# A change to a kernel

A Trainium2 kernel in raw Bass. Each change is traced through the code before it is run; then its result is given, and at the end why.

## The inputs

The reference program's inputs, by name, type and shape:

~~~text
x: float32 [128, 32, 128]
ctx_1024: float32 [128, 257, 128]
mask_BxS2_bk0: bool [128, 257]
mask_Bx1x1xS2_if1: int32 [128, 1, 1, 257]
L0_xattn_g1: float32 [128]
L0_xattn_b1: float32 [128]
L0_xattn_g2: float32 [128]
L0_xattn_b2: float32 [128]
L0_xattn_Wq: float32 [128, 1024]
L0_xattn_Wkv: float32 [128, 2048]
L0_xattn_Wout: float32 [1024, 128]
L0_attn_W_in: float32 [128, 128]
L0_attn_b_in: float32 [128]
L0_attn_W_gate: float32 [128, 128]
L0_attn_b_gate: float32 [128]
L0_attn_forget_lambda: float32 [128]
L0_ffn_w_gate: float32 [384, 128]
L0_ffn_w_up: float32 [384, 128]
L0_ffn_w_down: float32 [128, 384]
L1_xattn_W_q: float32 [128, 128]
L1_xattn_b_q: float32 [128]
L1_xattn_W_k: float32 [128, 128]
L1_xattn_b_k: float32 [128]
L1_xattn_W_v: float32 [128, 128]
L1_xattn_b_v: float32 [128]
L1_xattn_W_o: float32 [128, 128]
L1_xattn_b_o: float32 [128]
L1_attn_W_qkv: float32 [128, 384]
L1_attn_b_qkv: float32 [384]
L1_attn_W_proj: float32 [128, 128]
L1_attn_b_proj: float32 [128]
L1_ffn_gate_w: float32 [16, 128]
L1_ffn_w_gate_up: float32 [16, 128, 128]
L1_ffn_w_down: float32 [16, 64, 128]
L1_ffn_shared_w_gate: float32 [352, 128]
L1_ffn_shared_w_up: float32 [352, 128]
L1_ffn_shared_w_down: float32 [128, 352]
L1_ffn_shared_gate_w: float32 [1, 128]
~~~

## The kernel

This version passes the check below. Parts that the changes do not touch are left out, as marked.

~~~python
from contextlib import ExitStack
import numpy as np
import concourse.bass as bass
from concourse import mybir
F32 = mybir.dt.float32
BF16 = mybir.dt.bfloat16
F32R = mybir.dt.float32r
U8 = mybir.dt.uint8
I32 = mybir.dt.int32
ALU = mybir.AluOpType
ACT = mybir.ActivationFunctionType
AX = mybir.AxisListType
ds = bass.ds
P = 128
B, L, D = 128, 32, 128
N_CTX = 257
TOK = B * L
TILES = TOK // P
# ... lines 19 to 24 left out
GROUPS = 4
# ... lines 26 to 28 left out
KEY_STEP = P // L
KEY_TILES = 3
# ... lines 31 to 39 left out
E_N, E_FF = 16, 64
# ... lines 41 to 43 left out
HI, LO = 0, 1
PASSES = ((LO, HI), (HI, LO), (HI, HI))
# ... lines 46 to 101 left out
def layer_norm_T(k, name, yT):
    nc = k.nc
    with ExitStack() as stack:
# ... lines 105 to 107 left out
        z_ready, turned, copied = k.sem(f"{name}_z_ready"), k.sem(f"{name}_turned"), k.sem(f"{name}_copied")
        with nc.Block() as block:
            @block.vector
            def _(dve):
                with dve.Fori(0, CHUNKS // 4) as g:
                    for i in range(4):
# ... lines 114 to 119 left out
                        last.then_inc(z_ready, 1)
            @block.tensor
            def _(pe):
                pe.sem_inc(turned, 2)
                with pe.Fori(0, CHUNKS // 4) as g:
                    for i in range(4):
                        c, u = g * 4 + i, i % 2
                        pe.wait_ge(z_ready, c + 1)
# ... lines 128 to 132 left out
            def _(act):
                act.sem_inc(copied, 2)
                with act.Fori(0, CHUNKS // 4) as g:
                    for i in range(4):
                        c, u = g * 4 + i, i % 2
                        act.wait_ge(turned, c + 3)
                        nc.scalar.activation(yT[:, ds(c * CH, CH)], bank[u][:], ACT.Copy).then_inc(copied, 1)
                act.wait_ge(copied, CHUNKS + 2)
def key_order(cols, kt):
    return cols.rearrange("p (j t c) -> p t c j", j=KEY_STEP, t=2)[:, kt]
def setup(k, io):
# ... lines 144 to 160 left out
    k.ctx_tail = sb("ctx_tail", [B, D])
# ... lines 162 to 176 left out
    with ExitStack() as stack:
# ... lines 178 to 186 left out
        m0, m1 = tb("m0", [B, N_CTX], U8), tb("m1", [B, N_CTX], I32)
        m0b, m1b = tb("m0b", [B, N_CTX], BF16), tb("m1b", [B, N_CTX], BF16)
# ... lines 189 to 195 left out
        stats_ready = k.sem("x_stats_ready")
# ... lines 197 to 199 left out
        loads = [
# ... lines 201 to 205 left out
            (k.ctx_tail[:], io["ctx_1024"][:, N_CTX - 1, :]),
# ... lines 207 to 211 left out
            (m0[:], io["mask_BxS2_bk0"].bitcast(U8).rearrange("(b s) -> b s", b=B)), (m1[:], io["mask_Bx1x1xS2_if1"].rearrange("b o u s -> b (o u s)")),
# ... lines 213 to 260 left out
        with nc.Block() as block:
# ... lines 262 to 289 left out
            def _(dve):
                dve.wait_ge(x_loaded, 16)
                with dve.Fori(0, TILES // 4) as g:
                    for j in range(4):
                        last = tile_stats(k, g * 4 + j)
                    last.then_inc(stats_ready, 1)
                dve.wait_ge(stats_ready, TILES // 4)
# ... lines 297 to 323 left out
            def _(act):
                for dst, src in first[0::2]:
                    act.dma_start(dst, src).then_inc(first_loaded, 16)
                for n in range(len(groups)):
                    act.wait_ge(turned, n + 1)
                    nc.scalar.activation(*filled(n), ACT.Copy).then_inc(copied, 1)
# ... lines 330 to 352 left out
def wait(eng, sem, count):
    if not isinstance(count, int) or count > 0:
        eng.wait_ge(sem, count)
# ... lines 356 to 368 stand in the diff
def xattn0_inputs(k, io, stack):
    nc = k.nc
    k.latT = stack.enter_context(nc.sbuf_tensor("latT", [P, TOK], F32))
    k.tailT = stack.enter_context(nc.sbuf_tensor("tailT", [P, B], F32))
    with ExitStack() as st:
# ... lines 374 to 379 left out
        scaled, affine_ready, stored = k.sem("lat_scaled"), k.sem("lat_affine_ready"), [k.sem(f"lat_stored{u}") for u in range(2)]
        tail_z, tail_scaled, tail_turned, tail_stored = (k.sem(f"ctx_tail_{n}") for n in ("z", "scaled", "turned", "stored"))
# ... lines 382 to 384 left out
        with nc.Block() as block:
            @block.vector
            def _(dve):
                nc.vector.tensor_scalar(tail[:, 0, :], k.ctx_tail[:], mean[:, TILES:TILES + 1], rstd[:, TILES:TILES + 1],
                                        ALU.subtract, ALU.mult).then_inc(tail_z, 1)
                with dve.Fori(0, CHUNKS // 2) as g:
                    c = g * 2
                    for u in range(2):
# ... lines 393 to 400 left out
                        nc.vector.tensor_tensor(lat[:, u], z2[:, u], spread(k.g2), ALU.mult).then_inc(scaled, 1)
# ... lines 402 to 405 left out
            def _(pool):
# ... lines 407 to 410 left out
                with pool.Fori(0, CHUNKS // 2) as g:
                    c = g * 2
                    for u in range(2):
                        pool.wait_ge(scaled, c + (u + 1))
                        nc.gpsimd.tensor_tensor(lat[:, u], lat[:, u], spread(k.b2), ALU.add).then_inc(affine_ready, 1)
            @block.tensor
            def _(pe):
                pe.sem_inc(turned, 2)
                with pe.Fori(0, CHUNKS // 2) as g:
# ... lines 420 to 429 left out
            def _(act):
                act.sem_inc(copied, 2)
                with act.Fori(0, CHUNKS // 2) as g:
# ... lines 433 to 439 left out
            def _(sp):
                for u in range(2):
                    sp.sem_inc(stored[u], 16)
                with sp.Fori(0, CHUNKS // 2) as g:
# ... lines 444 to 450 left out
def xattn0(k, io):
    nc = k.nc
    with ExitStack() as stack:
# ... lines 454 to 457 left out
        raw = sb("a_raw", [P, 4, 2, D])
        stats, mv = sb("a_stats", [P, 2, 2, 6]), sb("a_mv", [P, 2, 2, 2])
        var, rstd = sb("a_var", [P, 2, 2]), sb("a_rstd", [P, 2, 2])
        xn = sb("a_xn", [P, 8, 2, D])
        tail = sb("a_tail", [P, 8, D])
        xnT = sb("a_xnT", [P, 2, 8, even(KEYS0)], F32R)
        kept = sb("a_kept", [P, 2, BPT, N_CTX], BF16)
# ... lines 465 to 469 left out
        blocks = sb("a_blocks", [P, 2, KEY_STEP, KEY_TILES * P + 2 * L])
        probT = sb("a_probT", [P, 2, 4, KEY_TILES * P + 2 * L])
# ... lines 472 to 477 left out
        raw_loaded = [sem(f"a_raw_loaded{j}") for j in range(4)]
        kept_loaded = [sem(f"a_kept_loaded{u}") for u in range(2)]
        tail_loaded = [sem(f"a_tail_loaded{u}") for u in range(2)]
        stats_ready, mv_ready, var_ready, rstd_ready = sem("a_stats_ready"), sem("a_mv_ready"), sem("a_var_ready"), sem("a_rstd_ready")
        z_ready, scaled, xn_ready = sem("a_z_ready"), sem("a_scaled"), sem("a_xn_ready")
        xnT_hi, xnT_ready, keys_hi, keys_ready = (sem(f"a_{n}") for n in ("xnT_hi", "xnT_ready", "tile_keys_hi", "tile_keys_ready"))
        q_ready, q_hi, q_copied = sem("a_q_ready"), sem("a_q_hi"), sem("a_q_copied")
        scored, masked, exped, rinv_ready, prob_ready = (sem(f"a_{n}") for n in ("scored", "masked", "exped", "rinv_ready", "prob_ready"))
        blocks_ready = sem("a_blocks_ready")
        probT_loaded = [sem(f"a_probT_loaded{u}") for u in range(2)]
# ... lines 488 to 504 stand in the diff
            ahead, hg = quarter(j % 4)
            return qT[:, half, (j // 4 + ahead) % 2, :, 4 * hg:4 * hg + 4, :].rearrange("p b h l -> p h b l")
# ... lines 507 to 536 stand in the diff
                        sp.dma_start(tail[0:P:KEY_STEP, rows, :], k.lat_dram[ds((t + 2) * P, P), :].rearrange(
# ... lines 538 to 550 stand in the diff
                nc.gpsimd.memset(prob[:, :, :, KEYS0:], 0.0)
                nc.gpsimd.memset(blocks[:], 0.0)
                for half in (HI, LO):
                    nc.gpsimd.tensor_copy(xnT[:, half, :, KEYS0:], k.zero[:].unsqueeze(1).broadcast_to([P, 8, even(KEYS0) - KEYS0]))
                nc.gpsimd.memset(bias[:, :, 2 * P:2 * P + L], 0.0).then_inc(zeroed, 1)
# ... lines 556 to 578 stand in the diff
                        wait(pool, masked, (t + 1) * BPT * GROUPS)
                        lat = k.latT[:, ds((t + 2) * P, P)].rearrange("p (b l) -> p b l", l=L)
                        last = k.tailT[:, ds((t + 2) * BPT, BPT)].unsqueeze(2)
                        lat_half, last_half = ((lambda half, r=r: xnT[:, half, slots, r]) for r in (slice(2 * P, 2 * P + L), slice(KEYS0 - 1, KEYS0)))
                        nc.gpsimd.tensor_copy(lat_half(HI), lat)
                        nc.gpsimd.tensor_copy(last_half(HI), last).then_inc(keys_hi, 1)
                        wait_apart(k, pool, keys_hi, t + 3)
                        nc.gpsimd.tensor_tensor(lat_half(LO), lat, lat_half(HI), ALU.subtract)
                        nc.gpsimd.tensor_tensor(last_half(LO), last, last_half(HI), ALU.subtract)
                        wait_apart(k, pool, kept_loaded[u], (g + 2) * 16)
# ... lines 589 to 595 stand in the diff
                    s, n, par = g * 8 + j, (j + 3) % 8, (j + 1) % 2
                    if n % 4 == 0 and grp == 0:
                        dve.wait_ge(keys_ready, tile_of(g, j, 3) + 1)
                    wait_apart(k, dve, scored, s * 4 + (13 + grp))
                    nc.vector.tensor_tensor_reduce(
                        out=neg[:, grp, :], in0=score_ps[grp][:, 0:KEYS0], in1=bias[:, n, :], scale=-DH0 ** -0.5,
# ... lines 602 to 613 stand in the diff
                                            prob[:, n, :, 0:2 * P].rearrange("p g (r t c) -> p g r t c", t=2, c=L))
                        last = nc.vector.transpose(blocks[:, n, 0:2, 2 * P:3 * P].rearrange("p r (g l) -> p g r l", l=L),
                                                   prob[:, n, :, 2 * P:2 * P + 2 * L].rearrange("p g (r c) -> p g r c", c=L))
                    last.then_inc(blocks_ready, 1)
                def step(g, j):
                    s, t, u, b = g * 8 + j, tile_of(g, j), j // 4, j % 4
# ... lines 620 to 637 stand in the diff
                    if live(g, j, 4 * quarter(b)[0] - b):
                        dve.wait_ge(q_hi, (t + quarter(b)[0]) * 4 + (quarter(b)[1] + 1))
                        nc.vector.tensor_tensor(q_half(g, j, LO), q_ps[:].rearrange("p (h b l) -> p h b l", h=4, l=L),
                                                q_half(g, j, HI), ALU.subtract).then_inc(q_copied, 1)
                    if live(g, j, 3):
                        par = (j + 1) % 2
                        dve.wait_ge(exped, s * 4 + 16)
                        nc.vector.reciprocal(rinv[:, par, :], rsum[:, par, :]).then_inc(rinv_ready, 1)
# ... lines 646 to 649 left out
                    if live(g, j, 4):
                        dve.wait_ge(xnT_hi, s + 5)
                        nc.vector.tensor_tensor(ctx_cols(j, LO), carried_ctx(j), ctx_cols(j, HI), ALU.subtract).then_inc(xnT_ready, 1)
                    if b == 0 and live(g, j, -1):
# ... lines 654 to 660 stand in the diff
                def exp(g, j, grp):
                    s, par = g * 8 + j, (j + 1) % 2
                    act.wait_ge(masked, s * 4 + (13 + grp))
                    nc.scalar.activation(prob[:, par, grp, 0:KEYS0], neg[:, grp, :], ACT.Exp, bias=nmax[:, par, grp:grp + 1],
                                         scale=-1.0, accum_out=rsum[:, par, grp:grp + 1]).then_inc(exped, 1)
                def normalise(g, j):
                    act.wait_ge(rinv_ready, g * 8 + j + 3)
                    for grp in range(GROUPS):
                        part = prob[:, j % 2, grp, 0:KEYS0]
                        last = nc.scalar.activation(part, part, ACT.Copy, scale=rinv[:, j % 2, grp:grp + 1])
                    last.then_inc(prob_ready, 1)
                def copy_out(g, j):
                    s, b = g * 8 + j - 1, (j - 1) % 4
                    act.wait_ge(out_ready, s + 1)
                    if b == 0:
                        wait(act, proj_ready, tile_of(g, j, -1))
                    nc.scalar.activation(oT[:, :, b * L:(b + 1) * L].rearrange("p (f h) l -> p f h l", f=2),
# ... lines 678 to 683 stand in the diff
                        normalise(g, j)
                    if live(g, j, 3):
                        for grp in range(GROUPS):
                            exp(g, j, grp)
                    ahead, hg = quarter(b)
                    if live(g, j, 4 * ahead - b):
# ... lines 690 to 699 stand in the diff
                    s, n, un, bn = g * 8 + j, (j + 3) % 8, (j + 3) // 4 % 2, (j + 3) % 4
                    if grp == 0:
                        pe.wait_ge(xnT_ready, s + 4)
# ... lines 703 to 710 left out
                def values(g, j, kt):
                    s, u = g * 8 + j, j % 2
                    if kt == 0:
                        pe.wait_ge(probT_loaded[u], probT_loads(g, j))
                        wait(pe, oT_ready, s)
                    for half in range(2):
                        nc.tensor.matmul(out_ps[:, half, 0:2 * P], xn[:, j, kt, :], probs(u, kt, half),
                                         start=(kt == 0), stop=False)
                def tail_values(g, j):
# ... lines 720 to 724 left out
                    last.then_inc(out_ready, 1)
# ... lines 726 to 733 left out
                def step(g, j):
# ... lines 735 to 747 left out
                        last.then_inc(proj_ready, 1)
                    if here:
                        values(g, j, 0)
# ... lines 751 to 757 stand in the diff
    with ExitStack() as stack:
        sb = lambda name, shape: stack.enter_context(nc.sbuf_tensor(name, shape, F32))
        psum = lambda name: stack.enter_context(nc.psum_tensor(name, [P, CH], F32))
# ... lines 761 to 765 left out
        z_ready, ln_turned, ln_copied = sem("r_ln_z_ready"), sem("r_ln_turned"), sem("r_ln_copied")
# ... lines 767 to 773 left out
        with nc.Block() as block:
            @block.tensor
            def _(pe):
# ... lines 777 to 782 left out
                for c in range(CHUNKS):
                    pe.wait_ge(z_ready, c + 1)
# ... lines 785 to 792 left out
            def _(act):
# ... lines 794 to 800 left out
                for c in range(CHUNKS):
                    act.wait_ge(ln_turned, c + 1)
                    nc.scalar.activation(yT[:, c * CH:(c + 1) * CH], ln_ps[c % 2][:], ACT.Copy).then_inc(ln_copied, 1)
# ... lines 804 to 811 left out
            def _(dve):
                size, e, q, q2, t, rate = (sp_[:, j:j + 1] for j in range(6))
                nc.vector.scalar_tensor_tensor(size, k.lam, -1.0, k.lam, ALU.mult, ALU.max).then_inc(chain, 1)
                for c in range(CHUNKS):
# ... lines 816 to 820 left out
                    last.then_inc(z_ready, 1)
# ... lines 822 to 843 left out
        with nc.Block() as block:
            @block.gpsimd
            def _(pool):
                nc.gpsimd.memset(one[:], 1.0).then_inc(one_ready, 1)
                pool.sem_inc(rooted, 2)
                with pool.Fori(0, CHUNKS // 2) as g:
# ... lines 850 to 858 left out
            def _(act):
                act.wait_ge(one_ready, 1)
                with act.Fori(0, CHUNKS // 2) as g:
# ... lines 862 to 869 left out
            def _(dve):
# ... lines 871 to 900 left out
                with dve.Fori(0, CHUNKS // 2) as g:
# ... lines 902 to 904 left out
            def _(pe):
                pe.sem_inc(turned, 2)
                with pe.Fori(0, CHUNKS // 2) as g:
# ... lines 908 to 914 left out
def tensor_scale(k, name, stack, maxima, factor=None):
# ... lines 916 to 919 left out
    with ExitStack() as st:
        rows = st.enter_context(nc.sbuf_tensor(f"{name}_rows", [P, n, P], F32))
        rows_ps = st.enter_context(nc.psum_tensor(f"{name}_rows_ps", [P, CH], F32))
        with nc.Block() as block:
            @block.vector
            def _(dve):
# ... lines 926 to 931 left out
                scaled = 3
                if factor is not None:
                    nc.vector.tensor_scalar(q[:, 1], q[:, 1], factor, None, ALU.mult).then_inc(chain, 1)
                    scaled = 4
                    dve.wait_ge(chain, scaled)
                nc.vector.tensor_scalar(q[:, 2], q[:, 1], 1.0 / QMAX, 1e-12, ALU.mult, ALU.max).then_inc(chain, 1)
                dve.wait_ge(chain, scaled + 1)
                nc.vector.reciprocal(q[:, 3], q[:, 2]).then_inc(chain, 1)
                dve.wait_ge(chain, scaled + 2)
                if factor is not None:
                    nc.vector.tensor_scalar(q[:, 3], q[:, 3], factor, None, ALU.mult).then_inc(chain, 1)
                    dve.wait_ge(chain, scaled + 3)
# ... lines 944 to 950 left out
def ffn0(k, io):
    nc = k.nc
    with ExitStack() as stack:
# ... lines 954 to 957 left out
        up, gate = sb("f_up", [P, FB0, TOK]), sb("f_gate", [P, FB0, TOK])
# ... lines 959 to 964 left out
        with ExitStack() as st:
# ... lines 966 to 968 left out
            up_ps, gate_ps = ([st.enter_context(nc.psum_tensor(f"f_{n}{j}", [P, CH], F32)) for j in range(FB0)] for n in ("up", "gate"))
            scaled, y_ready, y_hi, y_lo, w_hi, w_lo = (sem(f"f_{n}") for n in ("y_scaled", "y_ready", "y_hi", "y_lo", "w_hi", "w_lo"))
            done = {"up": sem("f_up_done"), "gate": sem("f_gate_done")}
            copied = {"up": sem("f_up_copied"), "gate": sem("f_gate_copied")}
            maxed = {"up": sem("f_up_maxed"), "gate": sem("f_gate_maxed")}
            sides = (("up", up, up_ps, w_up), ("gate", gate, gate_ps, w_gate))
            with nc.Block() as block:
                @block.scalar
                def _(act):
                    def scale(c):
                        cols = ds(c * CH, CH)
                        nc.scalar.activation(yT[:, cols], yT[:, cols], ACT.Identity, bias=k.rne[:], scale=inv).then_inc(scaled, 1)
                    scale(0)
                    for w, whole in weights:
                        nc.scalar.activation(w[:, HI], whole[:], ACT.Copy).then_inc(w_hi, 1)
                    scale(1)
                    act.sem_inc(copied["gate"], FB0)
                    act.sem_inc(copied["up"], FB0)
                    def upper_half(c):
                        wait_apart(k, act, y_ready, c + 1)
                        nc.scalar.activation(y[:, HI, ds(c * CH, CH)], yT[:, ds(c * CH, CH)], ACT.Copy).then_inc(y_hi, 1)
                    def chunk(c, more):
                        if more:
                            upper_half(c + 1)
                        for n, t, ps, w in sides:
                            for j in range(FB0):
                                act.wait_ge(done[n], c * FB0 + (j + 1))
                                nc.scalar.activation(t[:, j, ds(c * CH, CH)], ps[j][:], ACT.Copy).then_inc(copied[n], 1)
                    upper_half(0)
                    with act.Fori(2, CHUNKS) as c:
                        scale(c)
                    with act.Fori(0, CHUNKS - 1) as c:
# ... lines 1001 to 1005 left out
                def _(dve):
                    def quantise(c):
                        cols = ds(c * CH, CH)
                        dve.wait_ge(scaled, c + 1)
# ... lines 1010 to 1018 left out
                    for n, (w, whole) in enumerate(weights):
                        dve.wait_ge(w_hi, n + 1)
                        nc.vector.tensor_tensor(w[:, LO], whole[:], w[:, HI], ALU.subtract).then_inc(w_lo, 1)
                    quantise(1)
                    with dve.Fori(0, CHUNKS - 2) as c:
# ... lines 1024 to 1029 left out
                def _(pool):
                    with pool.Fori(0, CHUNKS) as c:
                        cols = ds(c * CH, CH)
                        wait_apart(k, pool, y_hi, c + 1)
                        nc.gpsimd.tensor_tensor(y[:, LO, cols], yT[:, cols], y[:, HI, cols], ALU.subtract).then_inc(y_lo, 1)
                @block.tensor
                def _(pe):
                    pe.wait_ge(w_lo, 2)
                    with pe.Fori(0, CHUNKS) as c:
# ... lines 1039 to 1053 left out
        with nc.Block() as block:
            @block.scalar
            def _(act):
# ... lines 1057 to 1068 left out
                with act.Fori(1, ITEMS // 3 - 1) as g:
# ... lines 1070 to 1074 left out
            def _(pool):
                with pool.Fori(0, ITEMS) as n:
# ... lines 1077 to 1080 left out
            def _(dve):
# ... lines 1082 to 1098 left out
                with dve.Fori(1, ITEMS // 3 - 1) as g:
# ... lines 1100 to 1108 left out
        with nc.Block() as block:
            @block.scalar
            def _(act):
                with act.Fori(0, ITEMS // 2) as g:
# ... lines 1113 to 1118 left out
            def _(pool):
                with pool.Fori(0, ITEMS // 2) as g:
# ... lines 1121 to 1126 left out
            def _(dve):
# ... lines 1128 to 1138 left out
                with dve.Fori(0, ITEMS // 2 - 1) as g:
# ... lines 1140 to 1150 left out
        with nc.Block() as block:
            @block.scalar
            def _(act):
# ... lines 1154 to 1156 left out
                def two_chunks(c, more):
                    for u in range(2):
# ... lines 1159 to 1162 left out
                        nc.scalar.activation(part[:, u, 0:CH], down_ps[u][:], ACT.Copy).then_inc(down_copied, 1)
# ... lines 1164 to 1167 left out
                with act.Fori(0, CHUNKS // 2 - 1) as g:
# ... lines 1169 to 1171 left out
            def _(dve):
# ... lines 1173 to 1190 left out
                with dve.Fori(0, CHUNKS // 2 - 1) as g:
# ... lines 1192 to 1195 left out
            def _(pe):
# ... lines 1197 to 1203 left out
                with pe.Fori(0, CHUNKS // 2) as g:
# ... lines 1205 to 1213 left out
def xattn1(k, io):
    nc = k.nc
    sem = k.sem
    with ExitStack() as stack:
        sb = lambda name, shape, dt=F32: stack.enter_context(nc.sbuf_tensor(name, shape, dt))
        q_all = sb("b_q", [P, TOK])
        tailT = sb("b_tailT", [P, B])
        with ExitStack() as st:
# ... lines 1222 to 1225 left out
            z_ready, ln_turned, ln_copied = sem("b_ln_z_ready"), sem("b_ln_turned"), sem("b_ln_copied")
            tail, v_tail = (st.enter_context(nc.sbuf_tensor(n, [B, D], F32)) for n in ("b_tail", "b_v_tail"))
# ... lines 1228 to 1232 left out
            with nc.Block() as block:
                @block.sync
                def _(sp):
                    sp.dma_start(tail[:], io["ctx_1024"][:, N_CTX - 1, :]).then_inc(tail_loaded, 16)
# ... lines 1237 to 1240 left out
                def _(pe):
# ... lines 1242 to 1245 left out
                    for c in range(CHUNKS):
                        pe.wait_ge(z_ready, c + 1)
# ... lines 1248 to 1260 left out
                def _(act):
# ... lines 1262 to 1264 left out
                    for c in range(CHUNKS):
                        act.wait_ge(ln_turned, c + 1)
                        nc.scalar.activation(yT[:, c * CH:(c + 1) * CH], ln_ps[c % 2][:], ACT.Copy).then_inc(ln_copied, 1)
# ... lines 1268 to 1272 left out
                def _(dve):
                    for c in range(CHUNKS):
# ... lines 1275 to 1279 left out
                        last.then_inc(z_ready, 1)
# ... lines 1281 to 1284 left out
        raw = sb("b_raw", [P, 8, 2, D])
# ... lines 1286 to 1297 left out
        probT = sb("b_probT", [P, 2, CH])
# ... lines 1299 to 1307 left out
        raw_loaded = [sem(f"b_raw_loaded{j}") for j in range(8)]
# ... lines 1309 to 1313 left out
        out_ready, weight_ready, last_ready, own_ready, sum_ready, oT_ready, proj_ready, x_added = (
            sem(f"b_{n}") for n in ("out_ready", "weight_ready", "last_ready", "own_ready", "sum_ready", "oT_ready",
                                    "proj_ready", "x_added"))
        x_stats_ready, biased = sem("b_x_stats_ready"), sem("b_biased")
        LEAD, LAG = 5, 2
        def tile_of(g, j, ahead=0):
            return g * 2 + (j + ahead) // 4
        def upto(g, s, n):
            return min(s + n, B) if isinstance(g, int) else s + n
        with nc.Block() as block:
            @block.sync
            def _(sp):
                def load_raw(g, j):
                    sp.dma_start(raw[:, j % 8], io["ctx_1024"][ds(g * 8 + j, 1), 0:2 * P, :].rearrange(
                        "b (t p) d -> p (b t) d", p=P)).then_inc(raw_loaded[j % 8], 16)
                def load_kept(t, u):
                    sp.dma_start(kept[:, u], k.keep1[ds(t * BPT, BPT), :].unsqueeze(0).broadcast_to([P, BPT, N_CTX]))\
                        .then_inc(kept_loaded[u], 16)
# ... lines 1332 to 1334 left out
                def step(g, j):
                    s, t, u, b = g * 8 + j, tile_of(g, j), j // 4, j % 4
                    if live(g, j, 8):
                        wait(sp, in_turned, s + 1)
                        load_raw(g + 1, j)
                    if b == 1 and live(g, j, 8):
                        wait(sp, k_ready, (t + 1) * BPT)
                        wait(sp, keys_ready, t + 1)
                        load_kept(t + 2, u)
# ... lines 1344 to 1346 left out
                load_kept(0, 0)
                for j in range(3):
                    load_raw(0, j)
                run_steps(sp, step, LEAD)
            @block.gpsimd
            def _(pool):
                def step(g, j):
# ... lines 1354 to 1363 left out
                    if live(g, j, 1):
                        n, par = (j + 1) % 4, (j + 1) % 2
# ... lines 1366 to 1368 left out
                        wait(pool, out_ready, s)
                        nc.gpsimd.tensor_tensor(last_part[:, par].rearrange("p (g f) -> p g f", g=GROUPS),
# ... lines 1371 to 1373 left out
                        nc.gpsimd.tensor_tensor(weight[:, par].rearrange("p (g f) -> p g f", g=GROUPS),
# ... lines 1375 to 1384 left out
                run_steps(pool, step, LEAD)
            @block.vector
            def _(dve):
                def mask(g, j, grp):
                    s, n, par = g * 8 + j, (j + 2) % 8, j % 2
# ... lines 1390 to 1393 left out
                    nc.vector.tensor_tensor_reduce(
                        out=neg[:, par, grp, :], in0=score_ps[grp][:, 0:N_CTX], in1=bias[:, n, :], scale=-DH1 ** -0.5,
                        scalar=3.4e38, op0=ALU.add, op1=ALU.min, accum_out=nmax[:, par, grp:grp + 1]).then_inc(masked, 1)
                def step(g, j):
                    s, t, u, b = g * 8 + j, tile_of(g, j), j // 4, j % 4
                    if live(g, j, 0):
                        dve.wait_ge(turned[0], s + 1)
                        nc.vector.tensor_copy(probT[:, 0, :], turn_ps[0][:]).then_inc(probT_ready[0], 1)
# ... lines 1402 to 1429 left out
                    if live(g, j, 0):
                        dve.wait_ge(out_ready, s + 1)
# ... lines 1432 to 1436 left out
                run_steps(dve, step, LEAD, LAG + 1)
                dve.wait_ge(x_stats_ready, TILES)
            @block.scalar
            def _(act):
                def exp(g, j, grp):
                    s, n, par = g * 8 + j, (j + 2) % 4, j % 2
                    act.wait_ge(masked, s * 4 + (9 + grp))
                    nc.scalar.activation(prob[:, n, grp, :], neg[:, par, grp, :], ACT.Exp, bias=nmax[:, par, grp:grp + 1],
                                         scale=-1.0, accum_out=rsum[:, n, grp:grp + 1]).then_inc(exped, 1)
                def step(g, j):
                    s, t, u, b = g * 8 + j, tile_of(g, j), j // 4, j % 4
                    if live(g, j, 0):
                        act.wait_ge(turned[1], s + 1)
                        nc.scalar.activation(probT[:, 1, :], turn_ps[1][:], ACT.Copy).then_inc(probT_ready[1], 1)
                    if live(g, j, 4) or live(g, j, 0):
# ... lines 1452 to 1454 left out
                        nc.scalar.activation(turned_in[:, (j + 4) % 8, first:end], in_ps[:, first:end], ACT.Copy).then_inc(in_copied, 1)
# ... lines 1456 to 1460 left out
                    if live(g, j, 3):
                        act.wait_ge(v_done, s + 4)
                        nc.scalar.activation(v[:, (j + 3) % 8], turn_ps[1][:, 0:2 * P].rearrange("p (t d) -> p t d", d=D), ACT.Copy)\
# ... lines 1464 to 1471 left out
                run_steps(act, step, LEAD, LAG)
            @block.tensor
            def _(pe):
# ... lines 1475 to 1484 left out
                def turn(g, j, kt):
                    for grp in range(GROUPS):
                        last = nc.tensor.transpose(turn_ps[kt][:, grp * P:(grp + 1) * P],
                                                   prob[:, j % 4, grp, kt * P:(kt + 1) * P], k.ident[:])
                    last.then_inc(turned[kt], 1)
                def values(g, j, kt):
                    s = g * 8 + j
                    pe.wait_ge(probT_ready[kt], s + 1)
                    for grp in range(GROUPS):
                        rows = slice(grp * 32, grp * 32 + 32)
                        last = nc.tensor.matmul(out_ps[rows, 0:P], v[:, j, kt, rows], probT[:, kt, grp * P:(grp + 1) * P],
                                                start=False, stop=(kt == 1), skip_group_check=True)
                    return last
                def step(g, j):
# ... lines 1499 to 1506 left out
                    if here or ahead:
# ... lines 1508 to 1511 left out
                        if ahead:
                            n = (j + 4) % 8
                            pe.wait_ge(raw_loaded[n], (g + (j + 4) // 8 + 1) * 16)
                            for kt in range(2):
# ... lines 1516 to 1540 left out
                    if here:
# ... lines 1542 to 1547 left out
                        values(g, j, 1).then_inc(out_ready, 1)
# ... lines 1549 to 1559 left out
def attn1(k, io):
# ... lines 1561 to 1563 left out
    with ExitStack() as stack:
# ... lines 1565 to 1573 left out
        probT, out, oT = sb("s_probT", [P, GROUPS, P]), sb("s_out", [P, 2, D]), sb("s_oT", [P, P])
# ... lines 1575 to 1577 left out
        rows_ready, z_ready, y_turned, y_ready, qk_done, q_ready, keys_ready, spread_pool, spread_act, v_done, v_ready, biased = (
            sem(f"s_{n}") for n in ("rows_ready", "z_ready", "y_turned", "y_ready", "qk_done", "q_ready", "keys_ready", "spread_pool",
# ... lines 1580 to 1582 left out
        out_done, out_ready, out_turned, oT_ready, proj_done, x_added = (
            sem(f"s_{n}") for n in ("out_done", "out_ready", "out_turned", "oT_ready", "proj_done", "x_added"))
        x_stats_ready = sem("s_x_stats_ready")
        LEAD, LAG = 5, 2
        row_wide = lambda a, n: a.unsqueeze(2).broadcast_to([P, H, n])
        with nc.Block() as block:
            @block.gpsimd
            def _(pool):
                def step(g, u):
# ... lines 1592 to 1601 left out
                    if live_tile(g, u, 4):
                        xt = k.x[:, ds((t + 4) * D, D)]
                        wait(pool, z_ready, t + 5)
# ... lines 1605 to 1607 left out
            def _(dve):
                def step(g, u):
# ... lines 1610 to 1623 left out
                    if live_tile(g, u, 5):
                        wait(dve, y_turned, t + 4)
                        nc.vector.tensor_scalar(z[:, (u + 1) % 2], k.x[:, ds((t + 5) * D, D)], mean[:, ds(t + 5, 1)],
                                                rstd[:, ds(t + 5, 1)], ALU.subtract, ALU.mult).then_inc(z_ready, 1)
# ... lines 1628 to 1640 left out
                    if live_tile(g, u, 0):
# ... lines 1642 to 1644 left out
                        nc.vector.tensor_tensor(out[:, u % 2].rearrange("p (h e) -> p h e", e=DH1),
                                                out_ps[:, 0:D].rearrange("p (h e) -> p h e", e=DH1),
                                                row_wide(rinv[:, u % 2], DH1), ALU.mult).then_inc(out_ready, 1)
# ... lines 1648 to 1653 left out
            def _(act):
                def step(g, u):
                    t = g * 4 + u
                    if live_tile(g, u, 4):
                        act.wait_ge(y_turned, t + 5)
                        nc.scalar.activation(y[:, u], y_ps[:, 0:P].rearrange("p (b l) -> p b l", l=L).unsqueeze(2).broadcast_to([P, BPT, HG, L]),
                                             ACT.Copy).then_inc(y_ready, 1)
# ... lines 1661 to 1668 left out
                    if live_tile(g, u, 0):
                        act.wait_ge(turned, t + 1)
                        nc.scalar.activation(probT[:].rearrange("p g q -> p (g q)"), turn_ps[:], ACT.Copy).then_inc(probT_ready, 1)
# ... lines 1672 to 1688 left out
            def _(pe):
                def step(g, u):
                    t = g * 4 + u
                    if live_tile(g, u, 4):
                        pe.wait_ge(z_ready, t + 5)
# ... lines 1694 to 1728 left out
                    if live_tile(g, u, -1):
                        pe.wait_ge(out_ready, t)
                        wait(pe, x_added, t - 1)
                        nc.tensor.transpose(proj_ps[:, 0:P], out[:, (u - 1) % 2], k.ident[:]).then_inc(out_turned, 1)
                    if live_tile(g, u, 0):
                        pe.wait_ge(probT_ready, t + 1)
                        pe.wait_ge(v_ready, t + 1)
                        wait(pe, out_ready, t)
# ... lines 1737 to 1747 left out
        last = nc.tensor.matmul(out, w(a), x(b), start=(start and n == 0), stop=(stop and n == len(PASSES) - 1))
    return last
def moe_routing(k, yT, y, share, sh_row, weights, loads):
# ... lines 1751 to 1753 left out
    with ExitStack() as stack:
# ... lines 1755 to 1757 left out
        logits, rest, marked, first, second = (sb(f"mr_{n}", [P, TILES, E_N]) for n in ("logits", "rest", "marked", "first", "second"))
# ... lines 1759 to 1767 left out
        with nc.Block() as block:
# ... lines 1769 to 1790 left out
            def _(act):
                act.sem_inc(copied, 2)
                act.sem_inc(turned, 2)
                with act.Fori(0, CHUNKS // 2) as g:
                    c = g * 2
                    for u in range(2):
                        act.wait_ge(routed, c + (u + 1))
                        act.wait_ge(turned, c + (u + 1))
                        nc.scalar.activation(logitT[:, u, :], logit_ps[u][0:E_N, :], ACT.Copy).then_inc(copied, 1)
                        cols = ds((c + u) * CH, CH)
                        nc.scalar.activation(y[:, HI, cols], yT[:, cols], ACT.Copy).then_inc(y_hi, 1)
                act.wait_ge(loaded, 16 * len(loads))
                for halves, w in weights:
                    nc.scalar.activation(halves[:, HI], w, ACT.Copy).then_inc(w_hi, 1)
                act.wait_ge(w_hi, len(weights))
            @block.gpsimd
            def _(pool):
                with pool.Fori(0, CHUNKS) as c:
                    cols = ds(c * CH, CH)
                    wait_apart(k, pool, y_hi, c + 1)
                    nc.gpsimd.tensor_tensor(y[:, LO, cols], yT[:, cols], y[:, HI, cols], ALU.subtract).then_inc(y_lo, 1)
# ... lines 1812 to 1824 left out
        with nc.Block() as block:
            @block.vector
            def _(dve):
# ... lines 1828 to 1840 left out
                nc.vector.scalar_tensor_tensor(rest[:], first[:], -NEG0, logits[:], ALU.mult, ALU.add).then_inc(chain, 1)
# ... lines 1842 to 1880 left out
            def _(pool):
                for halves, w in weights:
                    nc.gpsimd.tensor_tensor(halves[:, LO], w, halves[:, HI], ALU.subtract).then_inc(w_lo, 1)
# ... lines 1884 to 1886 left out
        with nc.Block() as block:
# ... lines 1888 to 1896 left out
            def _(act):
                act.sem_inc(comb_copied, 2)
                with act.Fori(0, CHUNKS // 2) as g:
                    c = g * 2
                    for u in range(2):
                        act.wait_ge(comb_turned, c + (u + 1))
                        act.wait_ge(comb_stored[u], g * 16 + 16)
                        nc.scalar.activation(combT[:, u, :], comb_ps[u][0:E_N, :], ACT.Copy).then_inc(comb_copied, 1)
# ... lines 1905 to 1915 left out
def moe1(k, io):
# ... lines 1917 to 1920 left out
    with ExitStack() as stack:
# ... lines 1922 to 1972 left out
        with nc.Block() as block:
# ... lines 1974 to 2034 left out
            def _(act):
                def step(g, i):
# ... lines 2037 to 2047 left out
                    if after(g, i, 1):
# ... lines 2049 to 2051 left out
                        nc.scalar.activation(hidden[slot(i - 1)][0:r1, HI, :], full[0:r1, (i - 1) % 2, :], ACT.Copy).then_inc(hi_ready, 1)
                    if not current(g):
                        return
                    if j == ITEMS - 1:
                        act.wait_ge(down_done, c * ITEMS + PAIRS)
                        wait(act, total_ready, c)
                        nc.scalar.activation(experts[:], expert_ps[:], ACT.Copy).then_inc(experts_copied, 1)
                run(act, step)
            @block.gpsimd
            def _(pool):
                def step(g, i):
                    n, c, j = place(g, i)
                    u = i % 2
                    if after(g, i, 1):
# ... lines 2066 to 2068 left out
                        nc.gpsimd.tensor_tensor(h[0:r1, LO, :], full[0:r1, 1 - u, :], h[0:r1, HI, :], ALU.subtract).then_inc(lo_ready, 1)
# ... lines 2070 to 2152 left out
        step = 1
# ... lines 2154 to 2166 left out
    arrays, io = {}, {}
# ... lines 2168 to 2172 left out
        io[name] = nc.dram_tensor(f"in_{name}", a.shape, _mybir.dt.from_np(a.dtype), kind="ExternalInput").ap()
# ... lines 2174 to 2177 left out
~~~

## The check

Each version is built for the chip and then run in the instruction-level simulator with its race detector on. The run must end, and the outputs must be finite and agree with the reference within bounds. A version can fail by a data race, a semaphore race, a deadlock, NaN or inf, wrong values, a read of memory that it has not written, or a refusal by the build. The simulator fills memory that was never written with NaN and refuses most reads of bytes that still belong to an earlier tile. The race detector takes semaphore waits and drains, with what follows from them, as order. Queue order serves between TensorE's matmuls and transposes, except in the row-tile case below; on another engine it does not order a compute instruction's write after an earlier compute instruction's read, whatever the distance. It also counts as data races, when nothing orders them, two engines on one PSUM bank and 32-partition quadrant, reads included; two matmuls from different row tiles of one tiling mode into one bank and quadrant; and two Pool instructions in which different Q7 cores both read or both write the same 16 partitions, the cores being counted from each operand's start partition. A wait on an engine's compute instruction covers its earlier compute instructions. Most reads of SBUF or PSUM bytes last written under another tensor's name are refused, padding included.

## Change 1, to the kernel above

~~~diff
--- before.py
+++ after.py
@@ -356,13 +356,13 @@
 def wait_apart(k, eng, sem, count):
     eng.wait_ge(sem, count)
     eng.sem_inc(k.passed, 1)
-def run_steps(eng, step, lead, lag=0):
+def run_steps(eng, step, lead, lag=0, rest=8):
     for s in range(-lead, 8):
         step(s // 8, s % 8)
-    with eng.Fori(1, B // 8 - 1) as g:
+    with eng.Fori(1, (B - rest) // 8) as g:
         for j in range(8):
             step(g, j)
-    for s in range(B - 8, B + lag):
+    for s in range(B - rest, B + lag):
         step(s // 8, s % 8)
 def live(g, j, ahead, n=B):
     return not isinstance(g, int) or 0 <= 8 * g + j + ahead < n
@@ -488,17 +488,17 @@
         out_ready, oT_ready, proj_ready, x_added = (sem(f"a_{n}") for n in ("out_ready", "oT_ready", "proj_ready", "x_added"))
         zeroed = sem("a_zeroed")
         x_stats_ready = sem("a_x_stats_ready")
-        LEAD, LAG = 7, 1
+        LEAD, LAG, REST = 8, 1, 16
         def tile_of(g, j, ahead=0):
             return g * 2 + (j + ahead) // 4
         def quarter(b):
             return (1, 3) if b == 0 else (2, b - 1)
         def probT_loads(g, j):
-            return (g * 4 + (j // 2 + 2 + j % 2)) * 64
+            return (g * 4 + (j // 2 + 3)) * 64
         def probs(n, kt, half):
             return probT[:, n, 2 * half:2 * half + 2, kt * P:(kt + 1) * P]
         def carried_ctx(j):
-            return probT[:, (j + 1) % 2, :, KEY_TILES * P:].rearrange("p i (k m) -> p k i m", k=2 * KEY_STEP)
+            return probT[:, j % 2, :, KEY_TILES * P:].rearrange("p i (k m) -> p k i m", k=2 * KEY_STEP)
         def ctx_cols(j, half):
             return xnT[:, half, (j + 4) % 8, 0:2 * P].rearrange("p (k i m) -> p k i m", k=2 * KEY_STEP, i=4)
         def q_half(g, j, half):
@@ -507,30 +507,30 @@
         with nc.Block() as block:
             @block.sync
             def _(sp):
-                def load_raw(g, j):
-                    sp.dma_start(raw[:, j % 4], io["ctx_1024"][ds(g * 8 + j, 1), 0:2 * P, :].rearrange(
+                def load_raw(b, j):
+                    sp.dma_start(raw[:, j % 4], io["ctx_1024"][ds(b, 1), 0:2 * P, :].rearrange(
                         "b (p t) d -> p (b t) d", t=2)).then_inc(raw_loaded[j % 4], 16)
                 def load_kept(t, u):
                     sp.dma_start(kept[:, u], k.keep0[ds(t * BPT, BPT), :].unsqueeze(0).broadcast_to([P, BPT, N_CTX]))\
                         .then_inc(kept_loaded[u], 16)
                 def spread_prob(g, j):
                     s, n = g * 8 + j, j % 2
-                    wait_apart(k, sp, blocks_ready, s + 6)
-                    if live(g, j, 3):
-                        wait_apart(k, sp, xnT_ready, s + 4)
+                    wait_apart(k, sp, blocks_ready, s + 7)
+                    if live(g, j, 4):
+                        wait_apart(k, sp, xnT_ready, s + 5)
                     wait(sp, out_ready, s + 1)
                     for i in range(4):
                         sp.dma_start(probT[:, n, i], blocks[i * L:(i + 1) * L, n]).then_inc(probT_loaded[n], 16)
                 def step(g, j):
                     s, t, u, b = g * 8 + j, tile_of(g, j), j // 4, j % 4
-                    if live(g, j, 8):
-                        if live(g, j, 4):
-                            wait_apart(k, sp, z_ready, s + 5)
-                        load_raw(g + 1, j)
+                    if live(g, j, 9):
+                        if live(g, j, 5):
+                            wait_apart(k, sp, z_ready, s + 6)
+                        load_raw(s + 9, j + 1)
                     if b == 0 and live(g, j, 8):
                         wait(sp, keys_ready, t + 1)
                         load_kept(t + 2, u)
-                    if live(g, j, 2) or live(g, j, 5):
+                    if live(g, j, 2) or live(g, j, 6):
                         spread_prob(g, j)
                     if b == 3 and live(g, j, 8):
                         rows = slice(4 * u, 4 * u + 4)
@@ -538,13 +538,11 @@
                             "(b l) d -> l b d", l=L)).then_inc(tail_loaded[u], 16)
                         sp.dma_start(tail[1:2, rows, :], k.ctx_tail_dram[ds((t + 2) * BPT, BPT), :].unsqueeze(0))\
                             .then_inc(tail_loaded[u], 16)
-                for j in range(8 - LEAD):
-                    load_raw(0, j)
-                load_kept(0, 0)
+                load_raw(0, 0)
                 for stored, count in k.latents_stored:
                     sp.wait_ge(stored, count)
                 sp.wait_ge(zeroed, 1)
-                run_steps(sp, step, LEAD)
+                run_steps(sp, step, LEAD, 0, REST)
             @block.gpsimd
             def _(pool):
                 nc.gpsimd.memset(tail[:], 0.0)
@@ -556,23 +554,23 @@
                 spread = lambda a: a[:].unsqueeze(1).broadcast_to([P, 2, D])
                 def step(g, j):
                     s, t, u, b = g * 8 + j, tile_of(g, j), j // 4, j % 4
-                    if live(g, j, 6):
-                        n, par = (j + 6) % 8, j % 2
-                        wait(pool, out_ready, s - 1)
-                        wait_apart(k, pool, rstd_ready, s + 7)
+                    if live(g, j, 7):
+                        n, par = (j + 7) % 8, (j + 1) % 2
+                        wait(pool, out_ready, s)
+                        wait_apart(k, pool, rstd_ready, s + 8)
                         for kt in range(2):
-                            last = nc.gpsimd.tensor_scalar(xn[:, n, kt, :], raw[:, (j + 6) % 4, kt, :], mv[:, par, kt, 0:1],
+                            last = nc.gpsimd.tensor_scalar(xn[:, n, kt, :], raw[:, (j + 7) % 4, kt, :], mv[:, par, kt, 0:1],
                                                            rstd[:, par, kt:kt + 1], ALU.subtract, ALU.mult)
                         last.then_inc(z_ready, 1)
-                        pool.wait_ge(z_ready, s + 7)
+                        pool.wait_ge(z_ready, s + 8)
                         nc.gpsimd.tensor_tensor(xn[:, n], xn[:, n], spread(k.g1), ALU.mult).then_inc(scaled, 1)
-                        pool.wait_ge(scaled, s + 7)
+                        pool.wait_ge(scaled, s + 8)
                         nc.gpsimd.tensor_tensor(xn[:, n], xn[:, n], spread(k.b1), ALU.add).then_inc(xn_ready, 1)
-                    if live(g, j, 7):
-                        par = (j + 1) % 2
-                        wait_apart(k, pool, mv_ready, s + 8)
+                    if live(g, j, 8):
+                        par = j % 2
+                        wait_apart(k, pool, mv_ready, s + 9)
                         nc.gpsimd.tensor_scalar(var[:, par], mv[:, par, :, 1], EPS, None, ALU.add).then_inc(var_ready, 1)
-                        pool.wait_ge(var_ready, s + 8)
+                        pool.wait_ge(var_ready, s + 9)
                         nc.gpsimd.tensor_tensor(rstd[:, par], var[:, par], k.minus_half[:, 0:2], ALU.pow).then_inc(rstd_ready, 1)
                     if b == 2 and live(g, j, 6):
                         slots = slice(4 * u, 4 * u + 4)
@@ -589,7 +587,7 @@
                         nc.gpsimd.tensor_scalar(bias[:, slots, 0:2 * P], kept[:, u, :, 0:2 * P], NEG0, -NEG0, ALU.mult, ALU.add)
                         nc.gpsimd.tensor_scalar(bias[:, slots, KEYS0 - 1:KEYS0], kept[:, u, :, 2 * P:N_CTX], NEG0, -NEG0,
                                                 ALU.mult, ALU.add).then_inc(keys_ready, 1)
-                run_steps(pool, step, LEAD)
+                run_steps(pool, step, LEAD, 0, REST)
             @block.vector
             def _(dve):
                 def mask(g, j, grp):
@@ -602,12 +600,12 @@
                         scalar=3.4e38, op0=ALU.add, op1=ALU.min, accum_out=nmax[:, par, grp:grp + 1]).then_inc(masked, 1)
                 def turn_blocks(g, j):
                     s, n = g * 8 + j, j % 2
-                    if live(g, j, 3) or live(g, j, 2):
-                        dve.wait_ge(probT_loaded[n], (g * 4 + (j // 2 + 2 + j % 2)) * 64)
-                    if live(g, j, 5):
-                        dve.wait_ge(xn_ready, s + 6)
+                    if live(g, j, 4) or live(g, j, 2):
+                        dve.wait_ge(probT_loaded[n], probT_loads(g, j))
+                    if live(g, j, 6):
+                        dve.wait_ge(xn_ready, s + 7)
                         last = nc.vector.transpose(blocks[:, n, :, KEY_TILES * P:].rearrange("p f (r t m) -> p t f m r", r=KEY_STEP, t=2),
-                                                   xn[:, (j + 5) % 8].rearrange("p t (c f) -> p t f c", f=KEY_STEP))
+                                                   xn[:, (j + 6) % 8].rearrange("p t (c f) -> p t f c", f=KEY_STEP))
                     if live(g, j, 2):
                         dve.wait_ge(prob_ready, s + 3)
                         nc.vector.transpose(blocks[:, n, :, 0:2 * P].rearrange("p r (t g l) -> p g r t l", t=2, l=L),
@@ -620,18 +618,18 @@
                     if live(g, j, 3):
                         for grp in range(GROUPS):
                             mask(g, j, grp)
-                    if live(g, j, 2) or live(g, j, 5):
+                    if live(g, j, 2) or live(g, j, 6):
                         turn_blocks(g, j)
-                    if live(g, j, 7):
-                        n, par = (j + 7) % 4, (j + 1) % 2
-                        dve.wait_ge(raw_loaded[n], (g * 2 + ((j + 7) // 4 + 1)) * 16)
+                    if live(g, j, 8):
+                        n, par = j % 4, j % 2
+                        dve.wait_ge(raw_loaded[n], (g * 2 + ((j + 8) // 4 + 1)) * 16)
                         for kt in range(2):
                             last = nc.vector.bn_stats(stats[:, par, kt, :], raw[:, n, kt, :])
                         last.then_inc(stats_ready, 1)
-                    if live(g, j, 7):
-                        par = (j + 1) % 2
-                        wait(dve, z_ready, s + 6)
-                        wait_apart(k, dve, stats_ready, s + 8)
+                    if live(g, j, 8):
+                        par = j % 2
+                        wait(dve, z_ready, s + 7)
+                        wait_apart(k, dve, stats_ready, s + 9)
                         for kt in range(2):
                             last = nc.vector.bn_aggr(mv[:, par, kt, :], stats[:, par, kt, :])
                         last.then_inc(mv_ready, 1)
@@ -654,7 +652,7 @@
                         wait_apart(k, dve, x_added, t)
                         tile_stats(k, t - 1).then_inc(x_stats_ready, 1)
                 dve.wait_ge(zeroed, 1)
-                run_steps(dve, step, LEAD, LAG)
+                run_steps(dve, step, LEAD, LAG, REST)
                 dve.wait_ge(x_stats_ready, TILES)
             @block.scalar
             def _(act):
@@ -678,6 +676,9 @@
                                          out_ps[:, :, 0:2 * P].rearrange("p f (h l) -> p f h l", l=L), ACT.Copy).then_inc(oT_ready, 1)
                 def step(g, j):
                     s, t, u, b = g * 8 + j, tile_of(g, j), j // 4, j % 4
+                    if live(g, j, 4):
+                        act.wait_ge(probT_loaded[j % 2], probT_loads(g, j))
+                        nc.scalar.activation(ctx_cols(j, HI), carried_ctx(j), ACT.Copy).then_inc(xnT_hi, 1)
                     if live(g, j, -1):
                         copy_out(g, j)
                     if live(g, j, 2):
@@ -690,10 +691,7 @@
                         act.wait_ge(q_ready, (t + ahead) * 4 + (hg + 1))
                         nc.scalar.activation(q_half(g, j, HI), q_ps[:].rearrange("p (h b l) -> p h b l", h=4, l=L),
                                              ACT.Copy).then_inc(q_hi, 1)
-                    if live(g, j, 4):
-                        act.wait_ge(probT_loaded[(j + 1) % 2], (g * 4 + (j // 2 + 3)) * 64)
-                        nc.scalar.activation(ctx_cols(j, HI), carried_ctx(j), ACT.Copy).then_inc(xnT_hi, 1)
-                run_steps(act, step, LEAD, LAG)
+                run_steps(act, step, LEAD, LAG, REST)
             @block.tensor
             def _(pe):
                 def score(g, j, grp):
@@ -751,7 +749,7 @@
                     if here:
                         values(g, j, 1)
                         tail_values(g, j)
-                run_steps(pe, step, LEAD, LAG)
+                run_steps(pe, step, LEAD, LAG, REST)
     k.xattn0_weights.close()
 def rglru0(k, io):
     nc = k.nc
~~~

### Trace

1. Hunks in order.
- `run_steps` gains `rest=8`. The loop bound becomes `(B - rest) // 8` and the epilogue starts at `B - rest`.
- Constants become `LEAD, LAG, REST = 8, 1, 16`. `probT_loads` becomes `j // 2 + 3`, and `carried_ctx` takes probT slot `j % 2`.
- SP: raw loads run 9 blocks ahead. `spread_prob` waits blocks_ready s+7 and xnT_ready s+5. The explicit `load_kept(0, 0)` is gone.
- Pool: z/scale/bias move to block s+7, var/rstd to s+8 (xn, mv, var, rstd).
- DVE: the ctx transpose moves to s+6, bn_stats/bn_aggr to s+8.
- ACT: the ctx HI copy moves from the end of the step to its start.
- SP, Pool, DVE, ACT and PE all pass REST.

2. Loop bounds. With B=128, the default rest=8 gives `Fori(1, 15)`, equal to the old `B // 8 - 1`; the epilogue still starts at 120. So xattn1 is unchanged. With rest=16 the loop covers g=1..13, s=8..111, and the epilogue runs 112 upward. `live` returns True for symbolic g, so the farthest lookahead must stay below 128: 111+9=120. With rest 8 it would have been 119+9=128, which explains REST. The prologue covers s=-8..7, with g=-1 and 0.

3. Raw loads. `load_raw(0, 0)` comes first, then step s loads block s+9 into slot `(j+1) % 4`. Step -8 loads block 1 and step -6 block 3, both without a wait since `live(g, j, 5)` is false. Step -5 loads block 4 into slot 0 and waits z_ready 1. In the middle, s=20 loads block 29 into slot 1, last holding block 25, and waits z_ready 26, which is block 25's z. Did DVE also finish reading it? z follows rstd_ready, mv_ready and stats_ready for that block, so bn_stats is covered. The last load is s=118, block 127. DVE waits `(g * 2 + ((j + 8) // 4 + 1)) * 16`: s=-8 gives 16, s=-1 gives 32 on slot 3 (block 7, its second load), and both match. The next increment on a slot follows z of its previous block, so no wait can be met by a later load.

4. kept. Does tile 0 still get loaded? At s=-8, b=0 and t=-2, `live(g, j, 8)` is true, `wait(sp, keys_ready, -1)` is skipped, and `load_kept(0, 0)` runs. Pool at s=-6 waits kept_loaded[0] at (g+2)*16=16. Step -4 loads tile 1 into slot 1. At s=0 the wait is keys_ready 1, which Pool step -6 gives.

5. Statistics chain parities. DVE at s aggregates block s+8 into `mv[:, j % 2]`. Pool's var uses the same slot in step s with mv_ready s+9, which is block s+8's count. Pool at the next step reads `par = (j + 1) % 2` for block s+7, the slot written one step earlier. Overwriting mv of block s+6 needs z of s+6: `wait(dve, z_ready, s + 7)` gives exactly that, and the var read precedes it.
 Can bn_stats overwrite stats of block s+6 while its bn_aggr is still reading? Queue order does not cover this on DVE. In the same step `turn_blocks` runs first and waits xn_ready s+7, block s+6's finished norm, which implies its mv_ready. At s=-8 and -7 no earlier user exists; from -6 on the wait is live.
 rstd of block s+6 is overwritten after Pool's z_ready s+8 wait. var's old reader is covered by rstd_ready s+8.

6. xn. Pool writes block s+7 into slot `(j+7) % 8`, formerly block s-1. PE's `values` at step s-1 reads that; `wait(pool, out_ready, s)` closes it. The ctx transpose at s reads slot `(j+6) % 8` after xn_ready s+7. Block s+6 was normalised in Pool step s-1.

7. blocks and probT counts. turn_blocks runs for `live 2 or live 6`: s=-6..125 without a gap, so blocks_ready after step s is s+7, as SP waits. Spreads begin at -6. For even s the spreads up to s-2 number s/2+3; for odd s they number (s+5)/2. The new formula gives both: s=-4 gives 64, s=-3 gives 64, s=20 gives 13*64, s=21 gives 13*64.
 The DVE wait before rewriting blocks[n] starts at s=-4, the first reuse. At -6 and -5 only the memset precedes, ordered by `dve.wait_ge(zeroed, 1)`. The zeroed remainder of blocks is therefore written before the first DMA reads it.

8. carried ctx. Block s+6 is spread at s into slot `j % 2`; ACT and DVE take block s+4 at step s, which was spread at s-2 into the same slot. `carried_ctx` agrees. The overwrite by spread(s) must follow both readers of step s. ACT's copy increments xnT_hi to s+5; DVE waits that, subtracts, and increments xnT_ready to s+5; SP waits s+5 when `live(g, j, 4)`. PE reads of the prob part are closed by out_ready s+1. Last trip: spread 123 waits xnT_ready 128; 124 and 125 have no ctx reader outstanding. Waiters on probT_loaded at count for s (DVE, ACT, PE) all precede spread(s) through blocks_ready, xnT_ready and out_ready, so the semaphore cannot be met early by other increments. Each wait takes full multiples of four DMAs at 16; the Trainium skill (DMA page) says only the full increments show the data landed, and that is what is asked.

9. Moved ACT copy and its neighbours. It writes `xnT[:, HI, (j+4)%8, 0:256]`, formerly block s-4, scored by PE at step s-7. ACT in step s-1 waited masked for block s+2, after those scores and DVE's old subtract. Pool's xnT writes touch columns from 2P on, so they are disjoint.
 The old trailing wait is gone from the end of the step: did exp rely on it? exp overwrites prob of block s+1, which DVE turned at step s-1; its own wait on masked of step s covers earlier DVE instructions. q HI still follows exp or its own q_ready wait, as printed.

10. Could the earlier ACT wait deadlock? ACT step s needs spread(s-2), which needs DVE step s-2, ACT's own xnT_hi from step s-2, and PE step s-2 (out_ready s-1). PE step s-2 needs oT_ready s-2, made by ACT's copy_out in step s-2, and spread(s-4). DVE step s-2 needs prob_ready from ACT step s-2 and xn_ready from Pool step s-3. Pool step s needs out_ready s (PE s-1) and mv from DVE step s, while DVE step s needs Pool step s-1. SP's load in step s precedes spread(s); DVE step s+1's bn_stats needs block s+9, loaded there. Every edge goes to an earlier step or an earlier place in one step.

11. tail and PE. The tail load at b=3 still follows spread's `wait(sp, out_ready, s + 1)`, block 4t+3. PE's `values` uses the new probT_loads directly. Much of PE's step is left out, but its printed waits (xnT_ready s+4, oT_ready s) keep their meaning. At s=-8 the printed pieces only start block 0's statistics and kept. No shape, buffer size or operand kind changes.

12. Weighing. The shift by one block is carried through counts, slots, guards and the epilogue. No fault was met. The riskiest new access is spread(s) overwriting the probT slot that ACT and DVE read in the same step; `wait_apart(k, sp, xnT_ready, s + 5)` closes it. The residual risk lies in the unseen PE lines. The forecast is a pass.

Verdict before the run: it passes the check (chance of passing: 88 in 100).

### Result

The version passed the check. It also gave the right result on a Trainium2 chip.

## Why change 1 passed

A near version failed with a data race:

~~~text
RaceCondition: Single-core race (core 0)
WRITE(a_kept) without proper synchronization with prior op WRITE(a_kept) that updates a_kept_loaded0 to 16, but this WRITE only waited on a_kept_loaded0 >= 0. Both are SDMA packets (numbered per (queue, engine) ring, over the whole run, in the order their producers registered them): prior is packets on HWDGE queue of SP (qSPDynamicHW) engines 0,1,2,3,4,5,6,7,8,9,10,11,12,13,14,15 (#46 on engine 0); current is packets on HWDGE queue of SP (qSPDynamicHW) engines 0,1,2,3,4,5,6,7,8,9,10,11,12,13,14,15 (#48 on engine 0): same ring (engine 0), but no packet from #46 up to (not including) #48 carries [cut]
[cut]
~~~

From that version to this one:

~~~diff
--- before.py
+++ after.py
@@ -540,5 +540,4 @@
                             .then_inc(tail_loaded[u], 16)
                 load_raw(0, 0)
-                load_kept(0, 0)
                 for stored, count in k.latents_stored:
                     sp.wait_ge(stored, count)
~~~

The easiest place to break was the first load of `kept` slot 0. `LEAD` grows from 7 to 8, and `run_steps` starts at `range(-lead, 8)`. At s=-8, g=-1 and j=0, so t=-2, u=0, b=0 and `live(g, j, 8)` holds. `wait(sp, keys_ready, t + 1)` has count -1 and is skipped, and `load_kept(t + 2, u)` becomes `load_kept(0, 0)`. With lead 7 the first b=0 step was s=-4, which loads tile 1, so the explicit `load_kept(0, 0)` was needed then. Now it would be a second load.

The near version kept that line. The message names the result: two SP writes of `a_kept`, the later having waited only for `a_kept_loaded0 >= 0`. The deciding rule is on the Trainium skill's DMA page: one queue or engine does not order a DMA's write after an earlier DMA's write of the same bytes, and a wait for the earlier one's full completion semaphore does. The message applies it.

The extra load would also put `kept_loaded[0]` 16 ahead: Pool's wait for 32 at s=2 could pass before tile 2 landed (not run). Deleting the line leaves one load per tile, so 16 at s=-6 means tile 0. The simulator run and the chip run both passed.

The trace in hindsight. Step 4 decided it: it finds that s=-8 issues `load_kept(0, 0)` with the wait skipped. It asks only whether tile 0 is still loaded, not that keeping the removed line would load it twice.

Step 11 is false in "only start block 0's statistics and kept": at s=-8 SP also runs `load_raw(s + 9, j + 1)`, raw block 1, as step 3 says.

The recounted bounds, raw slots, probT counts (13*64 at s=20 and s=21) and xnT waits agree with the code. Steps 10 and 11 lean on a PE step partly left out; the pass settles that doubt for this version.

To carry over. When a software pipeline's lead grows, recompute which guarded loads the new first step issues, and check that each explicit preload before the loop is neither missing nor issued a second time on the same slot and semaphore.
